# A change to a kernel

A Trainium2 kernel in Tile for eight cores. Each change is traced through the code before it is run; then its result is given, and at the end why.

## The inputs

From the reference program:

~~~python
kernel_name = 'mk_xattn_seq_d1_seqx_r4_fa4a87'
_drawn_inputs = setup_float32
def setup_float32(seed: int=0):
    np.random.seed(seed)
    _w = jnp.asarray
    def _rec_inputs():
        import jax
        import jax.numpy as jnp
        _rk = jax.random.key(0)
        x = -0.000125 + 0.9999 * jax.random.normal(jax.random.fold_in(_rk, 1), (16, 128, 1024), jnp.float32)
        _lenS = 128 - jax.random.randint(jax.random.fold_in(_rk, 7), (16,), 0, max(1, 128 // 4) + 1, jnp.int32)
        _lenS2 = 128 - jax.random.randint(jax.random.fold_in(_rk, 8), (16,), 0, max(1, 128 // 4) + 1, jnp.int32)
        _ctx_4096P = jax.random.normal(jax.random.fold_in(_rk, 11), (16, 16, 1024), jnp.float32)
        _ctx_4096c = jax.random.dirichlet(jax.random.fold_in(_rk, 511), 0.3 * jnp.ones((16,), jnp.float32), (16, 128))
        _ctx_4096t = jnp.einsum('bsk,bkd->bsd', _ctx_4096c, _ctx_4096P)
        _ctx_4096t = _ctx_4096t * jax.lax.rsqrt(jnp.mean(jnp.square(_ctx_4096t)) + 1e-12) * 0.953939
        ctx_4096 = -1.52775e-05 + 0.999936 * (_ctx_4096t + 0.3 * jax.random.normal(jax.random.fold_in(_rk, 611), (16, 128, 1024), jnp.float32))
        return (x, ctx_4096)
    x, ctx_4096 = _rec_inputs()
    def _L0_xattn_setup():
        import jax, jax.numpy as jnp
        import numpy as np
        B, C, N, H = (16, 128, 1024, 8)
        key = jax.random.key(0)
        ks = jax.random.split(key, 10)
        s = 0.02
        return {'rgb_emb': jax.random.normal(ks[0], (B, C, N), jnp.float32), 'geo_emb': jax.random.normal(ks[1], (B, C, N), jnp.float32), 'wq_rgb': jax.random.normal(ks[2], (C, C), jnp.float32) * s, 'wk_rgb': jax.random.normal(ks[3], (C, C), jnp.float32) * s, 'wv_rgb': jax.random.normal(ks[4], (C, C), jnp.float32) * s, 'wq_point': jax.random.normal(ks[5], (C, C), jnp.float32) * s, 'wk_point': jax.random.normal(ks[6], (C, C), jnp.float32) * s, 'wv_point': jax.random.normal(ks[7], (C, C), jnp.float32) * s, 'proj_r2p': jax.random.normal(ks[8], (C, C), jnp.float32) * s, 'proj_p2r': jax.random.normal(ks[9], (C, C), jnp.float32) * s}
    _L0_xattn_all = _L0_xattn_setup()
    _L0_xattn_in = {k: v for k, v in _L0_xattn_all.items() if k in ('wq_rgb', 'wk_rgb', 'wv_rgb', 'wq_point', 'wk_point', 'wv_point', 'proj_r2p', 'proj_p2r')}
    del _L0_xattn_all
    return {'x': x, 'ctx_4096': ctx_4096, 'L0_xattn_wq_rgb': _L0_xattn_in['wq_rgb'], 'L0_xattn_wk_rgb': _L0_xattn_in['wk_rgb'], 'L0_xattn_wv_rgb': _L0_xattn_in['wv_rgb'], 'L0_xattn_wq_point': _L0_xattn_in['wq_point'], 'L0_xattn_wk_point': _L0_xattn_in['wk_point'], 'L0_xattn_wv_point': _L0_xattn_in['wv_point'], 'L0_xattn_proj_r2p': _L0_xattn_in['proj_r2p'], 'L0_xattn_proj_p2r': _L0_xattn_in['proj_p2r']}
def setup_float32(seed=0):
    import zlib
    import numpy as np
    out = dict(_drawn_inputs(seed))
    spreads = {}
    factors = {'L0_xattn_wq_rgb': 8.0,
     'L0_xattn_wk_rgb': 8.0,
     'L0_xattn_wv_rgb': 5.733,
     'L0_xattn_wq_point': 8.0,
     'L0_xattn_wk_point': 8.0,
     'L0_xattn_wv_point': 6.041,
     'L0_xattn_proj_r2p': 5.559,
     'L0_xattn_proj_p2r': 5.836}
    for name, (base, spread) in spreads.items():
        noise = np.random.default_rng([zlib.crc32(name.encode()), seed]).standard_normal(out[name].shape)
        drawn = base * np.exp(spread * noise) if base else spread * noise
        out[name] = jnp.asarray(drawn.astype(out[name].dtype))
    for name, factor in factors.items():
        out[name] = (out[name] * factor).astype(out[name].dtype)
    return out
def setup_inputs():
    return {k: jnp.asarray(v).astype(jnp.bfloat16) for k, v in setup_float32(0).items()}
~~~

## The kernel

This version passes the check below.

~~~python
import concourse.bass as bass
import concourse.tile as tile
from concourse import mybir
from concourse.libnrt import PhysicalAddress, TRN2_NUM_CORES_PER_NODE
from concourse.replica_groups import get_dma_mask_from_physical, logical_to_physical_core_id
BF = mybir.dt.bfloat16
F32 = mybir.dt.float32
ACTF = mybir.ActivationFunctionType
ALU = mybir.AluOpType
AX = mybir.AxisListType
ENG = mybir.EngineType
C, N, D = 128, 1024, 16
NB = 2
HALF = 512
BIG = -(2.0 ** 100)
def input_shard_spec():
    return {
        "x": (("core_a", "core_b", "hbm"), None, None),
        "ctx_4096": (("core_a", "core_b", "hbm"), None, None),
    }
def kernel(tc, ins, outs):
    nc = tc.nc
    x, g, out = ins["x"], ins["ctx_4096"], outs[0]
    W = {k[len("L0_xattn_"):]: v for k, v in ins.items() if k.startswith("L0_xattn_")}
    sl = [slice(0, HALF), slice(HALF, N)]
    with (
        tc.sbuf_pool(name="const", bufs=1) as cp,
        tc.sbuf_pool(name="data", bufs=1) as dp,
        tc.psum_pool(name="bank", bufs=1) as pp,
    ):
        recv = [[dp.tile([C, N], BF, name=f"recv{r}_{b}") for b in range(NB)] for r in range(1, 8)]
        flat_recv = [t for row in recv for t in row]
        xs = [dp.tile([C, N], BF, name=f"x{b}") for b in range(NB)]
        gs = [dp.tile([C, N], BF, name=f"g{b}") for b in range(NB)]
        ot = [[dp.tile([C, HALF], BF, name=f"o{b}_{h}") for h in range(2)] for b in range(NB)]
        wt = {k: cp.tile([C, C], BF, name=f"n_{k}") for k in
              ("wq_rgb", "wk_rgb", "wk_point", "wq_point", "proj_p2r", "proj_r2p", "wv_point", "wv_rgb")}
        ident = cp.tile([C, C], BF, name="ident")
        mask = cp.tile([C, C], BF, name="mask")
        junk = cp.tile([C, HALF], BF, name="junk")
        QK = cp.tile([C, 2, C], BF, name="QK")
        KQ = cp.tile([C, 2, C], BF, name="KQ")
        PT = cp.tile([C, 2, C], BF, name="PT")
        VT = cp.tile([C, 2, C], BF, name="VT")
        groups = [[(r, 0, 0) for r in rs] for rs in ((1,), (2,), (4,), (5, 6), (3,), (7,))]
        groups += [[(r, 0, 1) for r in rs] for rs in ((1, 2, 4), (5, 6, 3), (7,))]
        groups += [[(r, 1, h) for r in rs for h in range(2)] for rs in ((1,), (4, 2), (5, 3), (6, 7))]
        sem_of = {p: i for i, gr in enumerate(groups) for p in gr}
        def bank(i, shape, dt=F32):
            return pp.tile(shape, dt, name=f"bank{i}")
        def dcopy(dst, src):
            nc.vector.tensor_copy(dst, src)
        def acopy(dst, src):
            nc.scalar.copy(dst, src)
        class Batch:
            def __init__(self, b):
                self.b = b
                t = lambda shape, nm, dt=BF: dp.tile(shape, dt, name=f"{nm}_{b}")
                self.xT = [t([C, 4, C], f"xT{h}") for h in range(2)]
                self.gT = [t([C, 4, C], f"gT{h}") for h in range(2)]
                self.M = t([C, C], "M")
                self.T = [t([C, C], f"T{i}") for i in range(2)]
                self.nm = [t([C, 1], f"nm{i}", F32) for i in range(2)]
                self.ssum = t([C, 2], "ss", F32)
                self.rs = t([C, 2], "rs", F32)
                self.A = [t([C, C], f"A{i}") for i in range(2)]
                self.At = [t([C, C], f"At{i}") for i in range(2)]
                self.B = [t([C, C], f"B{i}") for i in range(2)]
                self.V = [[t([C, HALF], f"V{i}{h}") for h in range(2)] for i in range(2)]
                self.po = {}
                self.pv = {}
            def tr(self, which, lo, n, bk):
                src = (xs, gs)[which][self.b]
                p = bank(bk, [C, n, C], BF)
                for k in range(n):
                    nc.tensor.transpose(p[:, k, :], src[:, (lo + k) * C:(lo + k + 1) * C], ident[:])
                return p
            def mm_M(self, pm, lo, n):
                for k in range(lo, lo + n):
                    nc.tensor.matmul(pm[:], lhsT=self.xT[k // 4][:, k % 4, :], rhs=self.gT[k // 4][:, k % 4, :],
                                     start=(k == 0), stop=(k == 7))
            def mm_T(self, i, bk):
                p = bank(bk, [C, C])
                nc.tensor.matmul(p[:], lhsT=self.M[:], rhs=QK[:, i, :], start=True, stop=True)
                return p
            def mm_mask(self, bk):
                p = bank(bk, [C, C])
                nc.tensor.matmul(p[:], lhsT=ident[:], rhs=mask[:], start=True, stop=False)
                return p
            def mm_S(self, i, p):
                l, r = (self.T[0][:], KQ[:, 0, :]) if i == 0 else (KQ[:, 1, :], self.T[1][:])
                nc.tensor.matmul(p[:], lhsT=l, rhs=r, start=False, stop=True)
            def rmax(self, i, p):
                nc.vector.tensor_reduce(out=self.nm[i][:], in_=p[:], axis=AX.X, op=ALU.max, negate=True)
            def exp(self, i, p):
                nc.scalar.activation(out=self.A[i][:], in_=p[:], func=ACTF.Exp, bias=self.nm[i][:],
                                     accum_out=self.ssum[:, i:i + 1])
            def tA(self, i):
                nc.vector.transpose(self.At[i][:], self.A[i][:])
            def recip(self):
                nc.vector.reciprocal(self.rs[:], self.ssum[:])
            def mm_B(self, i, bk):
                p = bank(bk, [C, C])
                nc.tensor.matmul(p[:], lhsT=self.At[i][:], rhs=PT[:, i, :], start=True, stop=True)
                return p
            def evB(self, i, p):
                if i == 0:
                    nc.scalar.activation(out=self.B[0][:], in_=p[:], func=ACTF.Copy, scale=self.rs[:, 0:1])
                else:
                    nc.vector.tensor_scalar_mul(self.B[1][:], p[:], self.rs[:, 1:2])
            def mm_V(self, i, h, bk):
                p = bank(bk, [C, HALF])
                nc.tensor.matmul(p[:], lhsT=VT[:, i, :], rhs=(gs, xs)[i][self.b][:, sl[h]], start=True, stop=True)
                return p
            def evV(self, eng, i, h, p, part=None):
                s_ = slice(0, HALF) if part is None else slice(part * 256, part * 256 + 256)
                eng(self.V[i][h][:, s_], p[:, s_])
            def resid(self, q, bk):
                self.po[q] = bank(bk, [C, 256])
                for i, src in enumerate((xs, gs)):
                    nc.tensor.matmul(self.po[q][:], lhsT=ident[:], rhs=src[self.b][:, q * 256:q * 256 + 256],
                                     start=(i == 0), stop=False)
            def mm_out(self, q):
                h, s_ = q // 2, slice((q % 2) * 256, (q % 2) * 256 + 256)
                nc.tensor.matmul(self.po[q][:], lhsT=self.B[0][:], rhs=self.V[0][h][:, s_], start=False, stop=False)
                nc.tensor.matmul(self.po[q][:], lhsT=self.B[1][:], rhs=self.V[1][h][:, s_], start=False, stop=True)
            def mm_out2(self, qa, qb):
                for i in range(2):
                    for q in (qa, qb):
                        s_ = slice((q % 2) * 256, (q % 2) * 256 + 256)
                        nc.tensor.matmul(self.po[q][:], lhsT=self.B[i][:], rhs=self.V[i][q // 2][:, s_],
                                         start=False, stop=(i == 1))
            def ev_out(self, eng, q):
                eng(ot[self.b][q // 2][:, (q % 2) * 256:(q % 2) * 256 + 256], self.po[q][:])
        def wtr(names, bk):
            p = bank(bk, [C, 2, C], BF)
            for i, k in enumerate(names):
                nc.tensor.transpose(p[:, i, :], wt[k][:], ident[:])
            return p
        def fill(n, cols=256):
            for _ in range(n):
                nc.tensor.matmul(pj[:, 0:cols], lhsT=junk[:, 0:C], rhs=junk[:, 0:cols], start=True, stop=True)
        with tc.manual_schedule(engines={ENG.PE, ENG.DVE, ENG.Activation, ENG.SP, ENG.Pool}):
            for h in range(2):
                nc.sync.dma_start(out=xs[0][:, sl[h]], in_=x[0, :, sl[h]])
                nc.sync.dma_start(out=gs[0][:, sl[h]], in_=g[0, :, sl[h]])
            for k in ("wq_rgb", "wk_rgb", "wk_point", "wq_point"):
                nc.sync.dma_start(out=wt[k][:], in_=W[k][:, :])
            nc.sync.dma_start(out=xs[1][:], in_=x[1, :, :])
            nc.sync.dma_start(out=gs[1][:], in_=g[1, :, :])
            nc.scalar.preload_act_table(ACTF.Exp)
            nc.vector.memset(junk[:], 0.0)
            nc.vector.memset(ident[:], 0.0)
            nc.vector.memset(mask[:], 0.0)
            nc.gpsimd.affine_select(out=ident[:], in_=ident[:], compare_op=ALU.not_equal, fill=1.0, base=0,
                                    pattern=[[-1, C]], channel_multiplier=1)
            m4 = mask[:].rearrange("p (a b) -> p a b", b=D)
            nc.gpsimd.affine_select(out=m4, in_=m4, compare_op=ALU.is_ge, fill=BIG, base=0,
                                    pattern=[[-D, 8], [0, D]], channel_multiplier=1)
            nc.gpsimd.affine_select(out=m4, in_=m4, compare_op=ALU.is_ge, fill=BIG, base=D - 1,
                                    pattern=[[D, 8], [0, D]], channel_multiplier=-1)
            for k in ("wv_point", "wv_rgb", "proj_p2r", "proj_r2p"):
                nc.gpsimd.dma_start(out=wt[k][:], in_=W[k][:, :])
            with tc.collective(replica_groups=[list(range(8))], shared_outs=[t[:] for t in flat_recv], sems=13) as cc:
                pj = bank(6, [C, HALF])
                fill(3, 512)
                fill(1, 256)
                a = Batch(0)
                p = a.tr(0, 0, 4, 0)
                dcopy(a.xT[0][:], p[:])
                p = a.tr(1, 0, 4, 1)
                acopy(a.gT[0][:], p[:])
                p = a.tr(0, 4, 4, 2)
                dcopy(a.xT[1][:], p[:])
                p = a.tr(1, 4, 2, 3)
                acopy(a.gT[1][:, 0:2, :], p[:])
                p = a.tr(1, 6, 2, 4)
                dcopy(a.gT[1][:, 2:4, :], p[:])
                pm = bank(5, [C, C])
                a.mm_M(pm, 0, 8)
                pqk = wtr(("wq_rgb", "wk_rgb"), 6)
                pkq = wtr(("wk_point", "wq_point"), 7)
                acopy(a.M[:], pm[:])
                dcopy(QK[:], pqk[:])
                nc.scalar.activation(out=KQ[:], in_=pkq[:], func=ACTF.Copy, scale=0.25)
                s0 = a.mm_mask(2)
                s1 = a.mm_mask(3)
                t0 = a.mm_T(0, 0)
                t1 = a.mm_T(1, 1)
                dcopy(a.T[0][:], t0[:])
                acopy(a.T[1][:], t1[:])
                pvt = wtr(("wv_point", "wv_rgb"), 4)
                ppt = wtr(("proj_p2r", "proj_r2p"), 7)
                dcopy(VT[:], pvt[:])
                acopy(PT[:], ppt[:])
                a.mm_S(0, s0)
                a.mm_S(1, s1)
                a.rmax(0, s0)
                a.rmax(1, s1)
                v10 = a.mm_V(1, 0, 4)
                v00 = a.mm_V(0, 0, 7)
                a.resid(0, 5)
                a.resid(1, 6)
                c = Batch(1)
                px0 = c.tr(0, 0, 4, 0)
                pg0 = c.tr(1, 0, 4, 1)
                a.exp(0, s0)
                a.exp(1, s1)
                a.evV(dcopy, 1, 0, v10, 0)
                a.tA(0)
                a.tA(1)
                a.recip()
                a.evV(acopy, 0, 0, v00)
                a.evV(dcopy, 1, 0, v10, 1)
                b0 = a.mm_B(0, 2)
                b1 = a.mm_B(1, 3)
                a.evB(0, b0)
                a.evB(1, b1)
                v01 = a.mm_V(0, 1, 7)
                a.mm_out2(0, 1)
                dcopy(c.xT[0][:], px0[:])
                acopy(c.gT[0][:], pg0[:])
                px1 = c.tr(0, 4, 4, 2)
                pg1 = c.tr(1, 4, 2, 3)
                pg2 = c.tr(1, 6, 2, 4)
                a.ev_out(dcopy, 0)
                a.ev_out(acopy, 1)
                dcopy(c.xT[1][:], px1[:])
                acopy(c.gT[1][:, 0:2, :], pg1[:])
                dcopy(c.gT[1][:, 2:4, :], pg2[:])
                a.resid(2, 0)
                a.resid(3, 1)
                pm = bank(5, [C, C])
                c.mm_M(pm, 0, 4)
                v11 = a.mm_V(1, 1, 6)
                c.mm_M(pm, 4, 4)
                a.evV(acopy, 0, 1, v01)
                a.evV(dcopy, 1, 1, v11)
                acopy(c.M[:], pm[:])
                s0 = c.mm_mask(2)
                s1 = c.mm_mask(3)
                t0 = c.mm_T(0, 4)
                t1 = c.mm_T(1, 5)
                dcopy(c.T[0][:], t0[:])
                acopy(c.T[1][:], t1[:])
                a.mm_out(2)
                a.mm_out(3)
                c.mm_S(0, s0)
                c.mm_S(1, s1)
                a.ev_out(dcopy, 2)
                a.ev_out(acopy, 3)
                c.rmax(0, s0)
                c.rmax(1, s1)
                v10 = c.mm_V(1, 0, 6)
                v00 = c.mm_V(0, 0, 7)
                c.resid(0, 0)
                c.resid(1, 1)
                c.resid(2, 4)
                c.resid(3, 5)
                c.exp(0, s0)
                c.exp(1, s1)
                c.evV(dcopy, 1, 0, v10, 0)
                c.tA(0)
                c.tA(1)
                c.recip()
                c.evV(acopy, 0, 0, v00)
                c.evV(dcopy, 1, 0, v10, 1)
                b0 = c.mm_B(0, 2)
                b1 = c.mm_B(1, 3)
                v01 = c.mm_V(0, 1, 7)
                v11 = c.mm_V(1, 1, 6)
                c.evB(0, b0)
                c.evB(1, b1)
                c.mm_out2(0, 1)
                c.evV(acopy, 0, 1, v01)
                c.evV(dcopy, 1, 1, v11)
                c.mm_out2(2, 3)
                c.ev_out(dcopy, 0)
                c.ev_out(acopy, 1)
                c.ev_out(dcopy, 2)
                c.ev_out(acopy, 3)
                for arm in tc.SwitchCoreId([ENG.Pool, ENG.SP], n=TRN2_NUM_CORES_PER_NODE):
                    rank = arm.logical % 8
                    base = arm.logical - rank
                    tgt = PhysicalAddress.from_phys(logical_to_physical_core_id(base, arm.node_id_4, trn_type="TRN2"))
                    if rank == 0:
                        cc.wait_entry_barrier(synchronizes=[])
                        waited = set()
                        def wait(r, b, h):
                            i = sem_of[(r, b, h)]
                            if i in waited:
                                return
                            waited.add(i)
                            n = 0
                            for r_, b_, h_ in groups[i]:
                                src = logical_to_physical_core_id(base + r_, arm.node_id_4, trn_type="TRN2")
                                n += get_dma_mask_from_physical(src, tgt.phys).bit_count()
                            cc.wait_inc(cc.sems[i], n,
                                        acquire=[recv[r_ - 1][b_][:, sl[h_]] for r_, b_, h_ in groups[i]])
                        def store(eng, r, b, hs):
                            s_ = slice(hs[0] * HALF, hs[-1] * HALF + HALF)
                            for h in hs:
                                if r:
                                    wait(r, b, h)
                            src = recv[r - 1][b][:, s_] if r else ot[b][hs[0]][:]
                            eng.dma_start(out=out[r * NB + b, :, s_], in_=src)
                        sp, pl = nc.sync, nc.gpsimd
                        for eng, r, b, hs in (
                            (sp, 0, 0, (0,)), (sp, 1, 0, (0,)), (sp, 2, 0, (0,)), (sp, 4, 0, (0,)), (sp, 5, 0, (0,)),
                            (sp, 6, 0, (0,)), (sp, 0, 0, (1,)), (sp, 3, 0, (0,)), (pl, 1, 0, (1,)), (sp, 7, 0, (0,)),
                            (sp, 4, 0, (1,)), (pl, 5, 0, (1,)), (sp, 2, 0, (1,)), (pl, 6, 0, (1,)), (sp, 3, 0, (1,)),
                            (sp, 7, 0, (1,)), (sp, 0, 1, (0,)), (pl, 0, 1, (1,)), (sp, 1, 1, (0, 1)), (sp, 4, 1, (0, 1)),
                            (sp, 2, 1, (0, 1)), (sp, 5, 1, (0, 1)), (sp, 3, 1, (0, 1)), (sp, 6, 1, (0, 1)),
                            (sp, 7, 1, (0, 1)),
                        ):
                            store(eng, r, b, hs)
                    else:
                        mask_e = get_dma_mask_from_physical(arm.pa.phys, tgt.phys)
                        for b in range(NB):
                            for h in range(2):
                                cc.remote_dma(recv[rank - 1][b][:, sl[h]], ot[b][h][:],
                                              remote_sem=cc.sems[sem_of[(rank, b, h)]],
                                              pid=tgt.pnc, routing_id=tgt.rid, dma_engine_mask=mask_e)
~~~

## The check

Each version is built for the chip and then run in the instruction-level simulator with its race detector on. The run must end, and the outputs must be finite and agree with the reference within bounds. A version can fail by a data race, a semaphore race, a deadlock, NaN or inf, wrong values, a read of memory that it has not written, or a refusal by the build. The simulator fills memory that was never written with NaN and refuses most reads of bytes that still belong to an earlier tile. Tile gives a tile its slot at its first write; tiles of one tag take their slots in the order in which the code first writes them, while other ready work may be reordered; a deadlock over slots is found when the kernel is built.

## Change 1, to the kernel above

~~~diff
--- before.py
+++ after.py
@@ -73,7 +73,9 @@
                 src = (xs, gs)[which][self.b]
                 p = bank(bk, [C, n, C], BF)
                 for k in range(n):
-                    nc.tensor.transpose(p[:, k, :], src[:, (lo + k) * C:(lo + k + 1) * C], ident[:])
+                    for r in range(4):
+                        rs = slice(32 * r, 32 * r + 32)
+                        nc.tensor.transpose(p[:, k, rs], src[rs, (lo + k) * C:(lo + k + 1) * C], ident[rs, rs])
                 return p
             def mm_M(self, pm, lo, n):
                 for k in range(lo, lo + n):
~~~

### Trace

1. The diff has one hunk, in `Batch.tr`. The single full transpose per `k` becomes a loop `for r in range(4)` with `rs = slice(32 * r, 32 * r + 32)`. It touches the output slice `p[:, k, rs]`, the source slice `src[rs, ...]`, and `ident[rs, rs]`. The PSUM tiles are those of `tr`: banks 0, 1, 2, 3, 4. No semaphore, tag or DMA changes.

2. Shapes for the first call, `a.tr(0, 0, 4, 0)`: `p` is `[128, 4, 128]` BF, so 4 * 128 * 2 = 1024 bytes per partition, inside one 2 KiB bank. At k=0, r=0 the source is `xs[0][0:32, 0:128]`, the identity is `ident[0:32, 0:32]`, and the output is `p[:, 0, 0:32]`, 128 partitions by 32 columns. Contraction runs over 32 partitions on both operands. `in.T @ identity` then gives [128, 32], which is what the output slice holds.

3. Are the values right? Row block r of the source, transposed, belongs in output columns 32r to 32r+31. `ident[rs, rs]` is a diagonal block of `ident`, hence a 32x32 identity, and `affine_select` with `compare_op=ALU.not_equal, fill=1.0` writes that diagonal after the memset. For k=3, r=3: source rows 96:128, columns 384:512, output bytes 960 to 1023. All 128 columns of each k are covered once. For `n=2` calls (`a.tr(1, 4, 2, 3)`, `a.tr(1, 6, 2, 4)`) the columns are 512:768 and 768:1024, again whole. No column is missed or doubled.

4. Are the operands legal? Both inputs begin at partition 0, 32, 64 or 96, the row positions that the Trainium skill's TensorE page allows. Output dtype is bf16, equal to the input's, as for the old transpose. Each run is 32 bf16 elements starting at a multiple of 64 bytes, so the two-at-a-time word write of a bf16 transpose lands where it is addressed. Nothing here points to a refusal.

5. Does clearing of the written bits hurt? Each transpose overwrites and never accumulates, and only bits are cleared, not the data of the neighbouring slices. The earlier r's columns survive, so that suspicion ends harmlessly.

6. Which part of the array does each instruction use? Before, contraction over 128 partitions used all four row groups, so successive transposes took the same rows. Now r=0 sits on row group 0 with operands at partitions 0:32, r=1 on group 1 at 32:64, r=2 on group 2, r=3 on group 3. The output starts at partition 0 and spans all 128 partitions, so every one of the four writes all four quadrants of bank 0.

7. Can r=0 and r=1 write at once? The Trainium skill's tensor engine page says small matmuls in distinct row groups run concurrently, with starts about 4 ns apart; completing in program order does not prevent overlapping writes. The skill's PSUM page says different row tiles cannot access one bank at the same time, that the instruction set does not restrict it, and that two such writes into one bank × quadrant raise a collision, or at small column counts give wrong data.

8. Does a line order them? Between the four calls in `for r in range(4)` nothing stands but the TensorE queue. All four write the same tile `p`, so they share one bank. Tile leaves two TensorE instructions to queue order, which is stated to be enough except across row tiles; each row tile would need its own PSUM tile. `manual_schedule` adds no wait between them. The pair r=0, r=1 at k=0 of the first call is therefore unordered, in bank 0, on partitions 0:128.

9. Other places: the boundary r=3 of k to r=0 of k+1 is again two different row tiles in one bank. `c.tr(0, 0, 4, 0)` and the rest repeat the pattern. `wtr` keeps full 128-row transposes, untouched. The evacuations such as `dcopy(a.xT[0][:], p[:])` still read the whole tile, a TensorE-to-Vector dependency that Tile tracks as before.

10. Weighing: shapes, values and alignment hold, so wrong output by arithmetic is not expected. The one fault is the set of row-tiled writes into a shared bank, present from the first `tr` call before anything is compared. The forecast is a PSUM bank conflict reported as a data race.

Verdict before the run: it fails with a data race (chance of passing: 12 in 100).

### Result

The version failed with a data race.

~~~text
concourse.bass_interp.WorkerRaceCondition: Worker process crashed during simulation: 1 (exit code 1), 2 (exit code 1), 3 (exit code 1), 4 (exit code 1), 5 (exit code 1), 6 (exit code 1), 7 (exit code 1), 8 (exit code 1)
Worker 1 raised bass_rust.PsumBankConflict: PSUM bank conflict (core 0): PE WRITE(bank0_198) and the earlier PE WRITE(bank0_198) both use PSUM bank 1, partitions 0-31, and nothing orders them: the earlier instruction is PE instruction #10 and engine PE is only synchronized with PE instructions through #0. PSUM collision: two Tensor Engine matmuls from different row tiles (stationary operands at SBUF partitions 0 and 32, tiling mode 32x128) write the same PSUM bank quadrant (partitions 0-127 and 0-127) without ordering. The PE array runs different row tiles of one tiling mode concurrently; on t [cut]
Prior Instruction I-199 :  PE Matmult wait:S[Pool_88]>=1 out=[dt.bfloat16@bank0_198_set:[[512, 128], [1, 32]]] in=[dt.bfloat16@ident_133_set:[[128, 32], [1, 32]], dt.bfloat16@x0_117_set:[[1024, 32], [1, 128]]] start_tensor_calc=True stop_tensor_calc=True is_transpose=True tile_size=(32, 128) tile_position=(0, 0) ldweights=False  layer=timed_kernel
Current Instruction I-200 :  PE Matmult out=[dt.bfloat16@bank0_198_set+32:[[512, 128], [1, 32]]] in=[dt.bfloat16@ident_133_set+4128:[[128, 32], [1, 32]], dt.bfloat16@x0_117_set+32768:[[1024, 32], [1, 128]]] start_tensor_calc=True stop_tensor_calc=True is_transpose=True tile_size=(32, 128) tile_position=(32, 0) ldweights=False  layer=timed_kernel
Prior Instruction Traceback:
File "kernel.py", line 171, in kernel
p = a.tr(0, 0, 4, 0)
File "kernel.py", line 78, in tr
nc.tensor.transpose(p[:, k, rs], src[rs, (lo + k) * C:(lo + k + 1) * C], ident[rs, rs])
~~~

## Trying a fix

Steps 7 and 8 found it. I-199 (`tile_position=(0, 0)`) and I-200 (`(32, 0)`) are r=0 and r=1 of k=0, both in `bank0_198`, the message's PSUM bank 1. Each row tile needs its own PSUM tile, but no spare banks remain, so each is evacuated before the next.

~~~diff
--- before.py
+++ after.py
@@ -70,12 +70,14 @@
                 self.po = {}
                 self.pv = {}
-            def tr(self, which, lo, n, bk):
+            def tr(self, which, lo, n, bk, ev):
                 src = (xs, gs)[which][self.b]
-                p = bank(bk, [C, n, C], BF)
-                for k in range(n):
-                    for r in range(4):
-                        rs = slice(32 * r, 32 * r + 32)
-                        nc.tensor.transpose(p[:, k, rs], src[rs, (lo + k) * C:(lo + k + 1) * C], ident[rs, rs])
-                return p
+                dst = (self.xT, self.gT)[which][lo // 4]
+                j = lo % 4
+                for r in range(4):
+                    rs = slice(32 * r, 32 * r + 32)
+                    p = bank(bk, [C, n, 32], BF)
+                    for k in range(n):
+                        nc.tensor.transpose(p[:, k, :], src[rs, (lo + k) * C:(lo + k + 1) * C], ident[rs, rs])
+                    ev(dst[:, j:j + n, rs], p[:])
             def mm_M(self, pm, lo, n):
                 for k in range(lo, lo + n):
@@ -169,14 +171,9 @@
                 fill(1, 256)
                 a = Batch(0)
-                p = a.tr(0, 0, 4, 0)
-                dcopy(a.xT[0][:], p[:])
-                p = a.tr(1, 0, 4, 1)
-                acopy(a.gT[0][:], p[:])
-                p = a.tr(0, 4, 4, 2)
-                dcopy(a.xT[1][:], p[:])
-                p = a.tr(1, 4, 2, 3)
-                acopy(a.gT[1][:, 0:2, :], p[:])
-                p = a.tr(1, 6, 2, 4)
-                dcopy(a.gT[1][:, 2:4, :], p[:])
+                a.tr(0, 0, 4, 0, dcopy)
+                a.tr(1, 0, 4, 1, acopy)
+                a.tr(0, 4, 4, 2, dcopy)
+                a.tr(1, 4, 2, 3, acopy)
+                a.tr(1, 6, 2, 4, dcopy)
                 pm = bank(5, [C, C])
                 a.mm_M(pm, 0, 8)
@@ -205,6 +202,6 @@
                 a.resid(1, 6)
                 c = Batch(1)
-                px0 = c.tr(0, 0, 4, 0)
-                pg0 = c.tr(1, 0, 4, 1)
+                c.tr(0, 0, 4, 0, dcopy)
+                c.tr(1, 0, 4, 1, acopy)
                 a.exp(0, s0)
                 a.exp(1, s1)
@@ -221,14 +218,9 @@
                 v01 = a.mm_V(0, 1, 7)
                 a.mm_out2(0, 1)
-                dcopy(c.xT[0][:], px0[:])
-                acopy(c.gT[0][:], pg0[:])
-                px1 = c.tr(0, 4, 4, 2)
-                pg1 = c.tr(1, 4, 2, 3)
-                pg2 = c.tr(1, 6, 2, 4)
+                c.tr(0, 4, 4, 2, dcopy)
+                c.tr(1, 4, 2, 3, acopy)
+                c.tr(1, 6, 2, 4, dcopy)
                 a.ev_out(dcopy, 0)
                 a.ev_out(acopy, 1)
-                dcopy(c.xT[1][:], px1[:])
-                acopy(c.gT[1][:, 0:2, :], pg1[:])
-                dcopy(c.gT[1][:, 2:4, :], pg2[:])
                 a.resid(2, 0)
                 a.resid(3, 1)
~~~

Each `bank` call in the r loop reuses one slot, so the next row tile's first write waits for the previous copy, which waited for its transposes. Writes inside one tile share a row group. All 1024 columns still reach `xT` or `gT`, and each tile takes 256 or 128 bytes. The new risk is a slot deadlock from copies now placed earlier, yet every copy follows its own transposes in program order, so a pass is likely. Chance of passing: 87 in 100.

The patched version passed the check.

The pass confirms that one `bank` tile per r, copied out before the next, satisfies the detector and keeps the values; the patched version was not run on a chip. It cures the fault, but gives up any overlap between the row tiles of one `tr` call. "no spare banks remain" is false for the first call: only `bank(6, ...)` had been written, so tags 0 to 5 and 7 were unused. It is nearer the truth at `c.tr(0, 0, 4, 0)`, where tags 2 to 7 hold values still to be read and only 0 and 1 are free, too few for four row tiles.

## Why change 1 failed

The deciding rule is in the Trainium skill's PSUM page: different row tiles must not write one bank × quadrant at the same time, and software has to order them. Before the change each transpose used all 128 rows, so no two row tiles existed and queue order was enough.

A chip would likely be harmed too: the page reports error 1004, measured on trn2, at four or more fp32 columns per matmul, and 32 bf16 columns fill 16 words. No run of this exact transpose on a chip is shown.

The trace in hindsight. The forecast was right. Steps 7 and 8 decided it.

Steps 6 and 8 are false on one number. "four quadrants of bank 0" and "in bank 0" take the tile's name for its place; the message gives PSUM bank 1. Step 1's list of banks 0 to 4 likewise holds only as tile names. The tile is shared either way, so the finding holds. The fill tile `bank(6, ...)` is written earlier and likely took another bank; no run shows which.

Later pairs, such as r=3 to the next k in step 9, were not reported. For step 4, the patched version passed with the same 32-row operands and runs of 32 bf16 elements. For step 5, it passed with several k written in turn into one tile, so earlier columns survived in the simulator; four r sharing one tile was never run to the end.

To carry over. When a transpose or matmul is split along its contraction partitions, check that row tiles of one tiling mode starting at different partitions do not write one PSUM bank × quadrant unless a wait or an explicit drain orders them, since the TensorE queue alone does not. A PSUM tile for each row tile gives that under Tile: the tiles lie in different banks, or the later one waits for the slot.
